# Conv-residual GRU kernel: staging buffers moved into the second x chunk, Toeplitz build done in one pass, weight split and first GRU step started earlier

A Trainium2 kernel in raw Bass, reviewed for correctness before it was run.

## The reference

~~~python
import numpy as np
import jax
import jax.numpy as jnp
def _softmax(x, axis=-1):
    return jax.nn.softmax(x, axis=axis)
def _gelu(x):
    return jax.nn.gelu(x, approximate=True)
def _silu(x):
    return jax.nn.silu(x)
def _sigmoid(x):
    return jax.nn.sigmoid(x)
def _layernorm(x, axis=-1, eps=1e-05):
    m = jnp.mean(x, axis=axis, keepdims=True)
    v = jnp.var(x, axis=axis, keepdims=True)
    return (x - m) / jnp.sqrt(v + eps)
def _scatter_add(tgt, idx, src, axis=0):
    return tgt.at[idx].add(src)
def _segment_sum(src, seg, n):
    return jax.ops.segment_sum(src, seg, n)
kernel_name = 'mk_cond_resid_d2_seqx_r4_56b5e0'
def setup_inputs(seed: int=0):
    np.random.seed(seed)
    _w = jnp.asarray
    def _rec_inputs():
        import jax
        import jax.numpy as jnp
        _rk = jax.random.key(seed)
        x = -0.000125 + 0.9999 * jax.random.normal(jax.random.fold_in(_rk, 1), (128, 64, 512), jnp.float32)
        _lenS = 64 - jax.random.randint(jax.random.fold_in(_rk, 7), (128,), 0, max(1, 64 // 4) + 1, jnp.int32)
        _lenS2 = 64 - jax.random.randint(jax.random.fold_in(_rk, 8), (128,), 0, max(1, 64 // 4) + 1, jnp.int32)
        cond_2048 = 0.000782532 + 0.100527 * jax.random.normal(jax.random.fold_in(_rk, 11), (128, 512), jnp.float32)
        return (x, cond_2048)
    x, cond_2048 = _rec_inputs()
    def _L0_cond_setup():
        import jax, jax.numpy as jnp
        import numpy as np
        key = jax.random.key(seed)
        k1, k2, k3 = jax.random.split(key, 3)
        B, L, D, K = (4, 1024, 512, 4)
        x = jax.random.normal(k1, (B, L, D), dtype=jnp.float32)
        w = jax.random.normal(k2, (K, 1, D), dtype=jnp.float32) * 0.1
        b = jax.random.normal(k3, (D,), dtype=jnp.float32) * 0.1
        return {'x': x, 'w': w, 'b': b}
    _L0_cond_all = _L0_cond_setup()
    _L0_cond_in = {k: v for k, v in _L0_cond_all.items() if k in ('b',)}
    del _L0_cond_all
    def _L1_cond_setup():
        import jax, jax.numpy as jnp
        import numpy as np
        B, T, D = (16, 128, 512)
        key = jax.random.key(seed)
        k0, k1, k2, k3 = jax.random.split(key, 4)
        scale = 1.0 / np.sqrt(D)
        return {'initial_state': jax.random.normal(k0, (B, D), jnp.float32), 'inputs': jax.random.normal(k1, (B, T, D), jnp.float32), 'W_ih': jax.random.normal(k2, (D, 3 * D), jnp.float32) * scale, 'W_hh': jax.random.normal(k3, (D, 3 * D), jnp.float32) * scale, 'b_ih': jnp.zeros((3 * D,), jnp.float32), 'b_hh': jnp.zeros((3 * D,), jnp.float32)}
    _L1_cond_all = _L1_cond_setup()
    _L1_cond_in = {k: v for k, v in _L1_cond_all.items() if k in ('W_ih', 'W_hh', 'b_ih', 'b_hh')}
    del _L1_cond_all
    return {'x': x, 'cond_2048': cond_2048, 'L0_cond_b': _L0_cond_in['b'], 'L1_cond_W_ih': _L1_cond_in['W_ih'], 'L1_cond_W_hh': _L1_cond_in['W_hh'], 'L1_cond_b_ih': _L1_cond_in['b_ih'], 'L1_cond_b_hh': _L1_cond_in['b_hh']}
def reference(x, cond_2048, L0_cond_b, L1_cond_W_ih, L1_cond_W_hh, L1_cond_b_ih, L1_cond_b_hh):
    import jax
    import jax.numpy as jnp
    def _L0_cond_ref(x, w, b):
        import jax, jax.numpy as jnp
        import numpy as np
        K = w.shape[0]
        D = x.shape[-1]
        y = jax.lax.conv_general_dilated(x, w, window_strides=(1,), padding=[(K - 1, 0)], feature_group_count=D, dimension_numbers=('NWC', 'WIO', 'NWC'))
        return y + b
    def _L1_cond_ref(initial_state, inputs, W_ih, W_hh, b_ih, b_hh):
        import jax, jax.numpy as jnp
        import numpy as np
        B, T, D = (16, 128, 512)
        def cell(h, x):
            gi = x @ W_ih + b_ih
            gh = h @ W_hh + b_hh
            i_r, i_z, i_n = jnp.split(gi, 3, axis=-1)
            h_r, h_z, h_n = jnp.split(gh, 3, axis=-1)
            r = jax.nn.sigmoid(i_r + h_r)
            z = jax.nn.sigmoid(i_z + h_z)
            n = jnp.tanh(i_n + r * h_n)
            h_new = (1.0 - z) * n + z * h
            return (h_new, h_new)
        xs = jnp.swapaxes(inputs, 0, 1)
        _, hs = jax.lax.scan(cell, initial_state, xs)
        return jnp.swapaxes(hs, 0, 1)
    x = x + _L0_cond_ref(x, cond_2048[:, None, :], L0_cond_b)
    x = x + _L1_cond_ref(cond_2048, x, L1_cond_W_ih, L1_cond_W_hh, L1_cond_b_ih, L1_cond_b_hh)
    return x
_drawn_inputs = setup_inputs
def setup_inputs(seed=0):
    import zlib
    import numpy as np
    out = dict(_drawn_inputs(seed))
    spreads = {'L1_cond_b_ih': (0.0, 0.1), 'L1_cond_b_hh': (0.0, 0.272)}
    factors = {}
    for name, (base, spread) in spreads.items():
        noise = np.random.default_rng([zlib.crc32(name.encode()), seed]).standard_normal(out[name].shape)
        drawn = base * np.exp(spread * noise) if base else spread * noise
        out[name] = jnp.asarray(drawn.astype(out[name].dtype))
    for name, factor in factors.items():
        out[name] = (out[name] * factor).astype(out[name].dtype)
    return out
~~~

## The kernel before

This version passed the check below.

~~~python
from contextlib import ExitStack
import concourse.bass as bass
from concourse import mybir
P = 128
F32 = mybir.dt.float32
F32R = mybir.dt.float32r
ALU = mybir.AluOpType
ACT = mybir.ActivationFunctionType
KW = 4
RING = 4
SLICE = 32
PIECE = 8
BANK = 512
def conv_residual_gru(
    nc: bass.Bass,
    x: bass.AP,
    taps: bass.AP,
    conv_b: bass.AP,
    w_ih: bass.AP,
    w_hh: bass.AP,
    b_ih: bass.AP,
    b_hh: bass.AP,
    out: bass.AP,
):
    B, T, D = x.shape
    K = taps.shape[0]
    NG = w_ih.shape[1]
    assert B == P and 2 * T == P and NG == 3 * D and D == 4 * P == BANK and K >= T and taps.shape[1] == D
    KB = D // P
    CH = D // (2 * P)
    GROUPS = P // SLICE
    PIECES = SLICE // PIECE
    NPIECE = CH * GROUPS * PIECES
    BPAIRS = BANK // P
    NBANK = CH * P // BPAIRS
    PBANKS = PIECE // BPAIRS
    STRIPS = P // SLICE
    def x_strip(k, q):
        c, g = k // 2, k % 2 * 2 + q // 2
        return c * 2 * P + q % 2 * P + g * SLICE
    R, Z, N = 0, D, 2 * D
    CHUNK_BANKS, GROUP_BANKS = NBANK // CH, NBANK // (CH * GROUPS)
    HALF_U = T // 2
    GCOLS = T * 2 * SLICE
    xres = nc.dram_tensor("xres", [GROUPS, B, T, 2 * SLICE], F32, kind="Internal").ap()
    top = [2048]
    def place(name, cols, dtype=F32, parts=P):
        t = nc.alloc_sbuf_tensor_at(name, [parts, cols], dtype, offset=top[0])
        top[0] += cols * KW
        return t
    x0_at = top[0]
    x_sb = [place(f"x_sb{c}", B * P) for c in range(CH)]
    x1_at = x0_at + B * P * KW
    toep1_at = top[0]
    top[0] += T * P * KW
    diag_at = top[0]
    diag = [place(f"diag{n}", PIECE * P) for n in range(2)]
    conv_bias = place("conv_bias", D)
    ident = place("ident", P + T)
    window = place("window", P + T, F32R)
    in_matrix = place("in_matrix", T)
    taps_at = top[0]
    taps_hi, taps_lo = (place(n, CH * P, F32R) for n in ("taps_hi", "taps_lo"))
    toep0_at = top[0]
    top[0] = toep1_at
    toep_span = place("toep_span", (toep0_at - toep1_at) // KW + T * P)
    to_toep0 = (toep0_at - toep1_at) // KW
    toep = [toep_span[:, to_toep0:to_toep0 + T * P], toep_span[:, 0:T * P]]
    stage_at = top[0]
    stage_odd = place("stage_odd", GCOLS)
    assert top[0] <= nc.SBUF_PARTITION_SIZE_BYTES - 64
    top[0] = toep1_at + HALF_U * P * KW
    stage_even = place("stage_even", GCOLS)
    assert top[0] <= diag_at
    top[0] = x0_at
    kept = place("kept", GROUPS * GCOLS)
    assert top[0] <= x1_at
    top[0] = stage_at
    taps_sb = place("taps_sb", CH * P)
    taps_plus = place("taps_plus", CH * P)
    lag0_row = place("lag0_row", 1)
    top[0] = taps_at
    h = place("h", D)
    assert top[0] <= toep0_at
    top[0] = toep0_at
    raw = [place(f"w_{name}_raw", KB * NG) for name in ("ih", "hh")]
    assert top[0] <= stage_at + GCOLS * KW
    top[0] = x1_at
    hi, lo = [], []
    for name in ("ih", "hh"):
        hi.append(place(f"w_{name}_hi", KB * NG, F32R))
        lo.append(place(f"w_{name}_lo", KB * NG, F32R))
    assert top[0] <= diag_at
    top[0] = diag_at
    hT_hi, hT_lo, xT_hi, xT_lo = (place(n, D, F32R) for n in ("hT_hi", "hT_lo", "xT_hi", "xT_lo"))
    xt = [place("xt0", D)]
    assert top[0] <= diag_at + (2 * PIECE * P + D) * KW
    top[0] = toep0_at
    xt += [place(f"xt{n}", D) for n in range(1, RING)]
    out_t = [place(f"out_t{n}", D) for n in range(RING)]
    pre_r, pre_z, r, z, n_gate = (place(n, D) for n in ("pre_r", "pre_z", "r", "z", "n_gate"))
    new_h, new_x, reset_h, pre_n = (place(n, D) for n in ("new_h", "new_x", "reset_h", "pre_n"))
    h_less_n = place("h_less_n", D)
    bias_ih, bias_hh = place("bias_ih", NG), place("bias_hh", NG)
    assert top[0] <= stage_at + GCOLS * KW
    def stage(g):
        if g >= GROUPS:
            return kept[:, (g - GROUPS) * GCOLS:(g - GROUPS + 1) * GCOLS]
        return (stage_odd if g % 2 else stage_even)[:, :]
    ctx = ExitStack()
    with ctx:
        bank = [ctx.enter_context(nc.psum_tensor(f"bank{n}", [P, BANK], F32)) for n in range(8)]
        ps_r, ps_z, ps_in, ps_hn, ps_xT, ps_hT = bank[:6]
        def sem(name):
            return ctx.enter_context(nc.semaphore(name))
        taps_loaded = sem("taps_loaded")
        lag0_row_set = sem("lag0_row_set")
        taps_plus_ready = sem("taps_plus_ready")
        taps_hi_ready = sem("taps_hi_ready")
        taps_lo_ready = sem("taps_lo_ready")
        window_ready = sem("window_ready")
        in_matrix_set = sem("in_matrix_set")
        x_loaded = [sem(f"x_loaded{c}") for c in range(CH)]
        shift_done = sem("shift_done")
        toep_even_ready = sem("toep_even_ready")
        toep_odd_ready = sem("toep_odd_ready")
        bias_loaded = sem("bias_loaded")
        diag_zeroed = sem("diag_zeroed")
        ident_set = sem("ident_set")
        diag_ready = sem("diag_ready")
        conv_done = sem("conv_done")
        stage_ready = sem("stage_ready")
        xres_stored = [sem(f"xres_stored{n}") for n in ("_even", "_odd")]
        raw_loaded = [sem(f"raw_loaded_{name}") for name in ("ih", "hh")]
        w_hi_ready = sem("w_hi_ready")
        w_lo_ready = sem("w_lo_ready")
        h0_loaded = sem("h0_loaded")
        gate_bias_loaded = sem("gate_bias_loaded")
        bias_rz_ready = sem("bias_rz_ready")
        xt_loaded = [sem(f"xt_loaded{n}") for n in range(RING)]
        xT_done = sem("xT_done")
        xT_hi_ready = sem("xT_hi_ready")
        xT_lo_ready = sem("xT_lo_ready")
        hT_done = sem("hT_done")
        hT_hi_ready = sem("hT_hi_ready")
        hT_lo_ready = sem("hT_lo_ready")
        gi_done = sem("gi_done")
        gh_r_done = sem("gh_r_done")
        gh_n_done = sem("gh_n_done")
        gh_z_done = sem("gh_z_done")
        new_x_ready = sem("new_x_ready")
        pre_r_ready = sem("pre_r_ready")
        r_ready = sem("r_ready")
        new_h_ready = sem("new_h_ready")
        reset_h_ready = sem("reset_h_ready")
        pre_n_ready = sem("pre_n_ready")
        n_ready = sem("n_ready")
        h_less_n_ready = sem("h_less_n_ready")
        pre_z_ready = sem("pre_z_ready")
        z_ready = sem("z_ready")
        z_part_ready = sem("z_part_ready")
        h_ready = sem("h_ready")
        out_ready = sem("out_ready")
        out_stored = [sem(f"out_stored{n}") for n in range(RING)]
        ROUNDS = T // RING
        assert T % RING == 0 and ROUNDS >= 3
        def rounds(eng, first, body):
            if first:
                for u in range(RING):
                    body(0, u)
            with eng.Fori(1 if first else 0, ROUNDS - 1) as i:
                for u in range(RING):
                    body(i, u)
            for u in range(RING):
                body(ROUNDS - 1, u)
        def last(i, u):
            return not isinstance(i, bass.RuntimeValue) and i == ROUNDS - 1 and u == RING - 1
        def thirds(k):
            return [slice(c, c + D) for c in range(k * NG, (k + 1) * NG, D)]
        block = ctx.enter_context(nc.Block())
        def shifts(late):
            return [(T + n if late else u, u) for n, u in enumerate(range(HALF_U if late else 0, T))]
        def to_toeplitz(copy, late, u):
            b = bank[u % 8]
            mask = in_matrix[:, u:u + 1]
            if late:
                return copy(toep[1][:, u * P:(u + 1) * P], b[:, 0:P], mask)
            if u >= HALF_U:
                return copy(toep[0][:, u * P:(u + 1) * P], b[:, P:2 * P], mask)
            both = toep_span[:, u * P:(u + 1) * P]
            both = bass.AP(both.tensor, both.offset, [both.ap[0], [to_toep0, CH], [1, P]])
            return copy(both, b[:, 0:CH * P].rearrange("p (c i) -> p c i", c=CH), mask)
        @block.sync
        def _(sp):
            def load_x(c, b0, b1):
                for half in range(2):
                    ch = (2 * c + half) * P
                    sp.dma_start(
                        x_sb[c][half * T:(half + 1) * T, b0 * P:b1 * P].rearrange("s (b i) -> s b i", i=P),
                        x[b0:b1, :, ch:ch + P].rearrange("b s i -> s b i"),
                    ).then_inc(x_loaded[c], 16)
            def store_group(g):
                sp.wait_ge(stage_ready, (g + 1) * GROUP_BANKS)
                sp.dma_start(xres[g].rearrange("b u e -> b (u e)"), stage(g)).then_inc(xres_stored[g % 2], 16)
            for c in range(CH):
                for half in range(2):
                    ch = (2 * c + half) * P
                    sp.dma_start(taps_sb[half * T:(half + 1) * T, (1 - c) * P:(2 - c) * P],
                                 taps[K - T:K, ch:ch + P]).then_inc(taps_loaded, 16)
            load_x(0, 0, B)
            load_x(1, 0, B // 2)
            store_group(0)
            store_group(1)
            store_group(2)
            load_x(1, B // 2, B)
            store_group(3)
            sp.wait_ge(diag_ready, NPIECE // CH)
            sp.wait_ge(xres_stored[1], 32)
            for which, w in enumerate((w_ih, w_hh)):
                for k in range(KB):
                    for q in range(STRIPS):
                        row = k * P + q * SLICE if which else x_strip(k, q)
                        sp.dma_start(raw[which][q * SLICE:(q + 1) * SLICE, k * NG:(k + 1) * NG],
                                     w[row:row + SLICE, :]).then_inc(raw_loaded[which], 16)
            def load_xt(u, back):
                sp.dma_start(
                    xt[u][:, 0:D // 2].rearrange("b (g o e) -> b g o e", g=GROUPS, o=1),
                    xres[:, :, bass.ds(back, 1), :].rearrange("g b o e -> b g o e"),
                ).then_inc(xt_loaded[u], 16)
                sp.dma_start(
                    xt[u][:, D // 2:D].rearrange("b (g e) -> b g e", g=GROUPS),
                    kept[:, :].rearrange("b (g u e) -> b g (u e)", g=GROUPS, u=T)[
                        :, :, bass.ds(back * (2 * SLICE), 2 * SLICE)],
                ).then_inc(xt_loaded[u], 16)
            sp.wait_ge(shift_done, T + HALF_U)
            sp.dma_start(h[:, :], taps).then_inc(h0_loaded, 16)
            sp.wait_ge(stage_ready, NBANK)
            load_xt(0, T - 1)
            sp.wait_ge(w_lo_ready, 2 * KB)
            for b, bias in ((b_ih, bias_ih), (b_hh, bias_hh)):
                sp.dma_start(bias[:, :], b.partition_broadcast(P)).then_inc(gate_bias_loaded, 16)
            for t in range(1, RING):
                load_xt(t, T - 1 - t)
            def step(i, u):
                sp.wait_ge(out_ready, i * RING + u + 1)
                t = i * RING + u
                sp.dma_start(out[:, bass.ds(t, 1), :].rearrange("b o d -> b (o d)"),
                             out_t[u][:, :]).then_inc(out_stored[u], 16)
                if isinstance(i, bass.RuntimeValue) or i < ROUNDS - 1:
                    load_xt(u, T - 1 - RING - u - i * RING)
            rounds(sp, False, step)
            for u in range(RING):
                sp.wait_ge(out_stored[u], 16 * ROUNDS)
        @block.gpsimd
        def _(pool):
            def ones_where(out, base, pattern):
                return nc.gpsimd.affine_select(out=out, in_=out, compare_op=ALU.not_equal, fill=1.0, base=base,
                                               pattern=pattern, channel_multiplier=1)
            nc.gpsimd.memset(lag0_row[:, :], 0.0).then_inc(lag0_row_set, 1)
            for n in range(2):
                pool.wait_ge(lag0_row_set, n + 1)
                ones_where(lag0_row[:, :], 1 - (n + 1) * T, [[0, 1]]).then_inc(lag0_row_set, 1)
            nc.gpsimd.memset(ident[:, :], 0.0).then_inc(ident_set, 1)
            pool.wait_ge(ident_set, 1)
            ones_where(ident[:, :], 0, [[-1, P + T]]).then_inc(ident_set, 1)
            nc.gpsimd.memset(in_matrix[:, :], 1.0).then_inc(in_matrix_set, 1)
            pool.wait_ge(in_matrix_set, 1)
            nc.gpsimd.affine_select(out=in_matrix[0:T, :], in_=in_matrix[0:T, :], compare_op=ALU.is_ge, fill=0.0,
                                    base=T - 1, pattern=[[-1, T]], channel_multiplier=-1).then_inc(in_matrix_set, 1)
            pool.wait_ge(in_matrix_set, 2)
            for n in range(2):
                nc.gpsimd.memset(diag[n][:, :], 0.0).then_inc(diag_zeroed, 1)
        @block.scalar
        def _(act):
            act.dma_start(conv_bias[:, :], conv_b.partition_broadcast(P)).then_inc(bias_loaded, 16)
            act.wait_ge(ident_set, 2)
            nc.scalar.activation(window[:, :], ident[:, :], ACT.Copy).then_inc(window_ready, 1)
            act.wait_ge(taps_plus_ready, 1)
            nc.scalar.activation(taps_hi[:, :], taps_plus[:, :], ACT.Copy).then_inc(taps_hi_ready, 1)
            act.wait_ge(in_matrix_set, 2)
            def shifted(late):
                for n, u in shifts(late):
                    if u % 2 == 0:
                        act.wait_ge(shift_done, n + 1)
                        to_toeplitz(lambda o, i, m: nc.scalar.activation(o, i, ACT.Identity, scale=m),
                                    late, u).then_inc(toep_even_ready, 1)
            shifted(False)
            act.wait_ge(diag_zeroed, 2)
            for p in range(NPIECE):
                c, i0 = p // (NPIECE // CH), p % (NPIECE // CH) * PIECE
                if p == NPIECE // CH:
                    act.wait_ge(xres_stored[0], 32)
                    shifted(True)
                if i0 == 0:
                    act.wait_ge(toep_even_ready, (T + c * HALF_U) // 2)
                    act.wait_ge(toep_odd_ready, (T + c * HALF_U) // 2)
                if p >= 2:
                    act.wait_ge(conv_done, (p - 1) * PBANKS)
                for half in range(2):
                    rows = slice(half * T, (half + 1) * T)
                    m = nc.scalar.activation(
                        diag[p % 2][rows, :].rearrange("s (i h u) -> s i h u", i=PIECE, h=2)[:, :, half, :],
                        toep[c][rows].rearrange("s (u i) -> s i u", u=T)[:, i0:i0 + PIECE, :], ACT.Copy)
                m.then_inc(diag_ready, 1)
            act.wait_ge(conv_done, NBANK)
            for which in range(2):
                act.wait_ge(raw_loaded[which], 16 * KB * STRIPS)
                for k in range(KB):
                    for cols in thirds(k):
                        m = nc.scalar.activation(hi[which][:, cols], raw[which][:, cols], ACT.Copy)
                        m.then_inc(w_hi_ready, 1)
                if which == 0:
                    act.wait_ge(hT_done, 1)
                    nc.scalar.activation(hT_hi[:, :], ps_hT[:, :], ACT.Copy).then_inc(hT_hi_ready, 1)
                    act.wait_ge(xT_done, 1)
                    nc.scalar.activation(xT_hi[:, :], ps_xT[:, :], ACT.Copy).then_inc(xT_hi_ready, 1)
            def step(i, u):
                t = i * RING + u
                act.wait_ge(pre_r_ready, t + 1)
                nc.scalar.activation(r[:, :], pre_r[:, :], ACT.Sigmoid).then_inc(r_ready, 1)
                if not last(i, u):
                    act.wait_ge(xT_done, t + 2)
                    nc.scalar.activation(xT_hi[:, :], ps_xT[:, :], ACT.Copy).then_inc(xT_hi_ready, 1)
                act.wait_ge(pre_n_ready, t + 1)
                nc.scalar.activation(n_gate[:, :], pre_n[:, :], ACT.Tanh).then_inc(n_ready, 1)
                act.wait_ge(pre_z_ready, t + 1)
                nc.scalar.activation(z[:, :], pre_z[:, :], ACT.Sigmoid).then_inc(z_ready, 1)
                if not last(i, u):
                    act.wait_ge(hT_done, t + 2)
                    nc.scalar.activation(hT_hi[:, :], ps_hT[:, :], ACT.Copy).then_inc(hT_hi_ready, 1)
            rounds(act, False, step)
        @block.vector
        def _(dve):
            dve.wait_ge(taps_loaded, 16 * 2 * CH)
            dve.wait_ge(lag0_row_set, 3)
            nc.vector.tensor_scalar(taps_plus[:, :], taps_sb[:, :], lag0_row[:, 0:1], None,
                                    ALU.add).then_inc(taps_plus_ready, 1)
            dve.wait_ge(taps_hi_ready, 1)
            nc.vector.tensor_tensor(taps_lo[:, :], taps_plus[:, :], taps_hi[:, :].bitcast(F32),
                                    ALU.subtract).then_inc(taps_lo_ready, 1)
            dve.wait_ge(in_matrix_set, 2)
            def shifted(late):
                for n, u in shifts(late):
                    if u % 2:
                        dve.wait_ge(shift_done, n + 1)
                        to_toeplitz(lambda o, i, m: nc.vector.tensor_scalar(o, i, m, None, ALU.mult),
                                    late, u).then_inc(toep_odd_ready, 1)
            shifted(False)
            dve.wait_ge(bias_loaded, 16)
            def low_part(lo_out, psum, hi_in, hi_ready, lo_ready, count):
                dve.wait_ge(hi_ready, count)
                nc.vector.tensor_tensor(lo_out[:, :], psum[:, :], hi_in[:, :].bitcast(F32),
                                        ALU.subtract).then_inc(lo_ready, 1)
            for m in range(NBANK):
                g, i0 = m // GROUP_BANKS, m % GROUP_BANKS * BPAIRS
                c = g // GROUPS
                if m == CHUNK_BANKS:
                    dve.wait_ge(xres_stored[0], 32)
                    shifted(True)
                dve.wait_ge(conv_done, m + 1)
                if i0 == 0 and g in (2, 3):
                    dve.wait_ge(xres_stored[g % 2], 16)
                i1 = (g % GROUPS) * SLICE + i0
                bias = conv_bias[:, c * 2 * P:(c + 1) * 2 * P].rearrange("b (h i) -> b i h", h=2)
                nc.vector.tensor_tensor(
                    stage(g).rearrange("b (u h i) -> b i h u", h=2, i=SLICE)[:, i0:i0 + BPAIRS],
                    bank[m % 8][:, :].rearrange("b (i h u) -> b i h u", i=BPAIRS, h=2),
                    bias[:, i1:i1 + BPAIRS, :].unsqueeze(3).to_broadcast([P, BPAIRS, 2, T]),
                    ALU.add,
                ).then_inc(stage_ready, 1)
            for which in range(2):
                for k in range(KB):
                    for n, cols in enumerate(thirds(k)):
                        dve.wait_ge(w_hi_ready, (which * KB + k) * 3 + n + 1)
                        m = nc.vector.tensor_tensor(lo[which][:, cols], raw[which][:, cols],
                                                    hi[which][:, cols].bitcast(F32), ALU.subtract)
                    m.then_inc(w_lo_ready, 1)
                if which == 0:
                    low_part(hT_lo, ps_hT, hT_hi, hT_hi_ready, hT_lo_ready, 1)
                    low_part(xT_lo, ps_xT, xT_hi, xT_hi_ready, xT_lo_ready, 1)
            dve.wait_ge(gate_bias_loaded, 32)
            nc.vector.tensor_tensor(bias_ih[:, 0:N], bias_ih[:, 0:N], bias_hh[:, 0:N],
                                    ALU.add).then_inc(bias_rz_ready, 1)
            dve.wait_ge(bias_rz_ready, 1)
            def step(i, u):
                t = i * RING + u
                dve.wait_ge(gi_done, t + 1)
                nc.vector.tensor_tensor(new_x[:, :], ps_in[:, :], bias_ih[:, N:NG], ALU.add).then_inc(new_x_ready, 1)
                dve.wait_ge(gh_r_done, t + 1)
                nc.vector.tensor_tensor(pre_r[:, :], ps_r[:, :], bias_ih[:, R:R + D], ALU.add).then_inc(pre_r_ready, 1)
                if not last(i, u):
                    low_part(xT_lo, ps_xT, xT_hi, xT_hi_ready, xT_lo_ready, t + 2)
                dve.wait_ge(gh_n_done, t + 1)
                nc.vector.tensor_tensor(new_h[:, :], ps_hn[:, :], bias_hh[:, N:NG], ALU.add).then_inc(new_h_ready, 1)
                dve.wait_ge(new_h_ready, t + 1)
                dve.wait_ge(r_ready, t + 1)
                nc.vector.tensor_tensor(reset_h[:, :], new_h[:, :], r[:, :], ALU.mult).then_inc(reset_h_ready, 1)
                dve.wait_ge(reset_h_ready, t + 1)
                nc.vector.tensor_tensor(pre_n[:, :], reset_h[:, :], new_x[:, :], ALU.add).then_inc(pre_n_ready, 1)
                dve.wait_ge(n_ready, t + 1)
                nc.vector.tensor_tensor(h_less_n[:, :], h[:, :], n_gate[:, :],
                                        ALU.subtract).then_inc(h_less_n_ready, 1)
                dve.wait_ge(gh_z_done, t + 1)
                nc.vector.tensor_tensor(pre_z[:, :], ps_z[:, :], bias_ih[:, Z:Z + D], ALU.add).then_inc(pre_z_ready, 1)
                dve.wait_ge(h_less_n_ready, t + 1)
                dve.wait_ge(z_ready, t + 1)
                nc.vector.tensor_tensor(h_less_n[:, :], z[:, :], h_less_n[:, :], ALU.mult).then_inc(z_part_ready, 1)
                dve.wait_ge(z_part_ready, t + 1)
                nc.vector.tensor_tensor(h[:, :], n_gate[:, :], h_less_n[:, :], ALU.add).then_inc(h_ready, 1)
                dve.wait_ge(h_ready, t + 1)
                if isinstance(i, bass.RuntimeValue) or i > 0:
                    dve.wait_ge(out_stored[u], 16 * i)
                for c in range(CH):
                    m = nc.vector.tensor_tensor(
                        out_t[u][:, c * 2 * P:(c + 1) * 2 * P].rearrange("b (h g i) -> b h g i", h=2, g=GROUPS),
                        xt[u][:, c * 2 * P:(c + 1) * 2 * P].rearrange("b (g h i) -> b h g i", h=2, g=GROUPS),
                        h[:, c * 2 * P:(c + 1) * 2 * P].rearrange("b (h g i) -> b h g i", h=2, g=GROUPS),
                        ALU.add)
                m.then_inc(out_ready, 1)
                if not last(i, u):
                    low_part(hT_lo, ps_hT, hT_hi, hT_hi_ready, hT_lo_ready, t + 2)
            dve.wait_ge(h0_loaded, 16)
            rounds(dve, True, step)
        @block.tensor
        def _(pe):
            pe.wait_ge(window_ready, 1)
            pe.wait_ge(taps_lo_ready, 1)
            def shift(late):
                for n, u in shifts(late):
                    if late:
                        if n == T:
                            pe.wait_ge(stage_ready, CHUNK_BANKS)
                        used = n - 8 if n >= T + 8 else 0
                    else:
                        used = n - 8
                    if used >= 0 and n >= 8 and not (late and n < T + 8):
                        ready = toep_odd_ready if u % 2 else toep_even_ready
                        pe.wait_ge(ready, used // 2 + 1)
                    for part in (taps_hi, taps_lo):
                        mm = nc.tensor.matmul(bank[u % 8][:, 0:CH * P], window[:, u:u + P], part[:, :],
                                              start=part is taps_hi, stop=part is taps_lo)
                    mm.then_inc(shift_done, 1)
            shift(False)
            pe.wait_ge(toep_even_ready, T // 2)
            pe.wait_ge(toep_odd_ready, T // 2)
            for p in range(NPIECE):
                c, i0 = p // (NPIECE // CH), p % (NPIECE // CH) * PIECE
                if p == NPIECE // CH:
                    shift(True)
                if i0 == 0:
                    pe.wait_ge(x_loaded[c], 64 if c else 32)
                pe.wait_ge(diag_ready, p + 1)
                for j in range(PIECE):
                    m = (p * PIECE + j) // BPAIRS
                    if j % BPAIRS == 0 and m >= 8:
                        pe.wait_ge(stage_ready, m - 7)
                    mm = nc.tensor.matmul(
                        bank[m % 8][:, j % BPAIRS * P:(j % BPAIRS + 1) * P],
                        x_sb[c][:, :].rearrange("s (b i) -> s i b", b=B)[:, i0 + j, :],
                        diag[p % 2][:, j * P:(j + 1) * P], start=True, stop=True)
                    if j % BPAIRS == BPAIRS - 1:
                        mm.then_inc(conv_done, 1)
            def transpose(psum, done, block_of):
                for k in range(KB):
                    mm = nc.tensor.transpose(psum[:, k * P:(k + 1) * P], block_of(k), ident[:, 0:P])
                mm.then_inc(done, 1)
            def h_block(k):
                return h[:, k * P:(k + 1) * P]
            def x_block(u):
                return lambda k: xt[u][:, k * P:(k + 1) * P]
            def block_product(psum, part_hi, part_lo, which, gate, k, start, stop):
                rows = slice(k * P, (k + 1) * P)
                cols = slice(k * NG + gate, k * NG + gate + D)
                for n, (a, w) in enumerate(((part_hi, hi), (part_hi, lo), (part_lo, hi))):
                    mm = nc.tensor.matmul(psum[:, :], a[:, rows], w[which][:, cols],
                                          start=start and n == 0, stop=stop and n == 2)
                return mm
            def product(psum, part_hi, part_lo, which, gate, start, stop):
                for k in range(KB):
                    mm = block_product(psum, part_hi, part_lo, which, gate, k,
                                       start and k == 0, stop and k == KB - 1)
                return mm
            def x_product(psum, gate, stop):
                return product(psum, xT_hi, xT_lo, 0, gate, True, stop)
            def h_product(psum, gate, start):
                return product(psum, hT_hi, hT_lo, 1, gate, start, True)
            pe.wait_ge(ident_set, 2)
            pe.wait_ge(h0_loaded, 16)
            pe.wait_ge(stage_ready, NBANK)
            transpose(ps_hT, hT_done, h_block)
            pe.wait_ge(xt_loaded[0], 32)
            transpose(ps_xT, xT_done, x_block(0))
            pe.wait_ge(xT_lo_ready, 1)
            for k in range(KB):
                pe.wait_ge(w_lo_ready, k + 1)
                for psum, gate, stop in ((ps_r, R, False), (ps_z, Z, False), (ps_in, N, True)):
                    mm = block_product(psum, xT_hi, xT_lo, 0, gate, k, k == 0, stop and k == KB - 1)
            mm.then_inc(gi_done, 1)
            pe.wait_ge(w_lo_ready, 2 * KB)
            def step(i, u):
                t = i * RING + u
                pe.wait_ge(hT_lo_ready, t + 1)
                h_product(ps_r, R, False).then_inc(gh_r_done, 1)
                if not last(i, u):
                    nxt = (u + 1) % RING
                    pe.wait_ge(xt_loaded[nxt], 32 * (i + (u + 1) // RING) + 32)
                    transpose(ps_xT, xT_done, x_block(nxt))
                h_product(ps_hn, N, True).then_inc(gh_n_done, 1)
                h_product(ps_z, Z, False).then_inc(gh_z_done, 1)
                if not last(i, u):
                    pe.wait_ge(xT_lo_ready, t + 2)
                    pe.wait_ge(pre_r_ready, t + 1)
                    x_product(ps_r, R, False)
                    pe.wait_ge(new_x_ready, t + 1)
                    x_product(ps_in, N, True)
                    pe.wait_ge(h_ready, t + 1)
                    transpose(ps_hT, hT_done, h_block)
                    pe.wait_ge(pre_z_ready, t + 1)
                    x_product(ps_z, Z, False).then_inc(gi_done, 1)
            rounds(pe, False, step)
_INS = ["x", "cond_2048", "L0_cond_b", "L1_cond_W_ih", "L1_cond_W_hh", "L1_cond_b_ih", "L1_cond_b_hh"]
_OUTS = [((128, 64, 512), "float32")]
def kernel(**inputs):
    import numpy as _np
    import concourse.bacc as _bacc
    from concourse import mybir as _mybir
    from concourse.bass_utils import run_bass_kernel_spmd as _run
    nc = _bacc.Bacc("TRN2", target_bir_lowering=False, num_devices=1, dynamic_dma_scratch_size=1024)
    arrays, args = {}, []
    for name in _INS:
        a = _np.ascontiguousarray(inputs[name])
        arrays[f"in_{name}_dram"] = a
        args.append(nc.dram_tensor(f"in_{name}_dram", a.shape, _mybir.dt.from_np(a.dtype), kind="ExternalInput").ap())
    for i, (shape, dtype) in enumerate(_OUTS):
        dt = _mybir.dt.from_np(_np.dtype(dtype))
        args.append(nc.dram_tensor(f"out_{i}_dram", shape, dt, kind="ExternalOutput").ap())
    conv_residual_gru(nc, *args)
    r = _run(nc, [arrays], core_ids=[0])
    return r.results[0]["out_0_dram"]
~~~

## The change

The change builds both Toeplitz matrices in one pass by taking the staging buffer out of the second matrix. Convolution groups 0 and 1 are staged in the two quarters of `x_sb[1]` that are loaded last, and each quarter is loaded once its store has drained. The recurrence starts earlier: the first step's second x half is copied on chip from `kept`, the x and h transposes are split into hi and lo after three weight blocks, and the recurrent weights are split in the order R, N, Z. The tensor engine then waits only for the gate it needs next.

~~~diff
--- before.py
+++ after.py
@@ -39,9 +39,8 @@
         c, g = k // 2, k % 2 * 2 + q // 2
         return c * 2 * P + q % 2 * P + g * SLICE
     R, Z, N = 0, D, 2 * D
     CHUNK_BANKS, GROUP_BANKS = NBANK // CH, NBANK // (CH * GROUPS)
-    HALF_U = T // 2
     GCOLS = T * 2 * SLICE
     xres = nc.dram_tensor("xres", [GROUPS, B, T, 2 * SLICE], F32, kind="Internal").ap()
     top = [2048]
     def place(name, cols, dtype=F32, parts=P):
@@ -66,13 +65,16 @@
     toep_span = place("toep_span", (toep0_at - toep1_at) // KW + T * P)
     to_toep0 = (toep0_at - toep1_at) // KW
     toep = [toep_span[:, to_toep0:to_toep0 + T * P], toep_span[:, 0:T * P]]
     stage_at = top[0]
-    stage_odd = place("stage_odd", GCOLS)
+    stages = [place("stage0", GCOLS)]
     assert top[0] <= nc.SBUF_PARTITION_SIZE_BYTES - 64
-    top[0] = toep1_at + HALF_U * P * KW
-    stage_even = place("stage_even", GCOLS)
-    assert top[0] <= diag_at
+    QUARTER = B // 4
+    assert QUARTER * P == GCOLS
+    top[0] = x1_at + 2 * GCOLS * KW
+    stages += [place(f"stage{n}", GCOLS) for n in (1, 2)]
+    assert top[0] == toep1_at
+    STAGE_OF = (1, 2, 0, 0)
     top[0] = x0_at
     kept = place("kept", GROUPS * GCOLS)
     assert top[0] <= x1_at
     top[0] = stage_at
@@ -105,9 +107,9 @@
     assert top[0] <= stage_at + GCOLS * KW
     def stage(g):
         if g >= GROUPS:
             return kept[:, (g - GROUPS) * GCOLS:(g - GROUPS + 1) * GCOLS]
-        return (stage_odd if g % 2 else stage_even)[:, :]
+        return stages[STAGE_OF[g]][:, :]
     ctx = ExitStack()
     with ctx:
         bank = [ctx.enter_context(nc.psum_tensor(f"bank{n}", [P, BANK], F32)) for n in range(8)]
         ps_r, ps_z, ps_in, ps_hn, ps_xT, ps_hT = bank[:6]
@@ -129,13 +131,14 @@
         ident_set = sem("ident_set")
         diag_ready = sem("diag_ready")
         conv_done = sem("conv_done")
         stage_ready = sem("stage_ready")
-        xres_stored = [sem(f"xres_stored{n}") for n in ("_even", "_odd")]
+        xres_stored = [sem(f"xres_stored{g}") for g in range(GROUPS)]
         raw_loaded = [sem(f"raw_loaded_{name}") for name in ("ih", "hh")]
         w_hi_ready = sem("w_hi_ready")
         w_lo_ready = sem("w_lo_ready")
         h0_loaded = sem("h0_loaded")
+        x0_kept_ready = sem("x0_kept_ready")
         gate_bias_loaded = sem("gate_bias_loaded")
         bias_rz_ready = sem("bias_rz_ready")
         xt_loaded = [sem(f"xt_loaded{n}") for n in range(RING)]
         xT_done = sem("xT_done")
@@ -174,23 +177,17 @@
             for u in range(RING):
                 body(ROUNDS - 1, u)
         def last(i, u):
             return not isinstance(i, bass.RuntimeValue) and i == ROUNDS - 1 and u == RING - 1
-        def thirds(k):
-            return [slice(c, c + D) for c in range(k * NG, (k + 1) * NG, D)]
+        def split_order(which):
+            parts = [(k, g) for k in range(KB) for g in (R, Z, N)] if which == 0 else \
+                    [(k, g) for g in (R, N, Z) for k in range(KB)]
+            return [slice(k * NG + g, k * NG + g + D) for k, g in parts]
         block = ctx.enter_context(nc.Block())
-        def shifts(late):
-            return [(T + n if late else u, u) for n, u in enumerate(range(HALF_U if late else 0, T))]
-        def to_toeplitz(copy, late, u):
-            b = bank[u % 8]
-            mask = in_matrix[:, u:u + 1]
-            if late:
-                return copy(toep[1][:, u * P:(u + 1) * P], b[:, 0:P], mask)
-            if u >= HALF_U:
-                return copy(toep[0][:, u * P:(u + 1) * P], b[:, P:2 * P], mask)
-            both = toep_span[:, u * P:(u + 1) * P]
-            both = bass.AP(both.tensor, both.offset, [both.ap[0], [to_toep0, CH], [1, P]])
-            return copy(both, b[:, 0:CH * P].rearrange("p (c i) -> p c i", c=CH), mask)
+        def to_toeplitz(copy, u):
+            first = toep_span[:, u * P:(u + 1) * P]
+            both = bass.AP(first.tensor, first.offset, [first.ap[0], [to_toep0, CH], [1, P]])
+            return copy(both, bank[u % 8][:, 0:CH * P].rearrange("p (c i) -> p c i", c=CH), in_matrix[:, u:u + 1])
         @block.sync
         def _(sp):
             def load_x(c, b0, b1):
                 for half in range(2):
@@ -200,44 +197,48 @@
                         x[b0:b1, :, ch:ch + P].rearrange("b s i -> s b i"),
                     ).then_inc(x_loaded[c], 16)
             def store_group(g):
                 sp.wait_ge(stage_ready, (g + 1) * GROUP_BANKS)
-                sp.dma_start(xres[g].rearrange("b u e -> b (u e)"), stage(g)).then_inc(xres_stored[g % 2], 16)
+                sp.dma_start(xres[g].rearrange("b u e -> b (u e)"), stage(g)).then_inc(xres_stored[g], 16)
             for c in range(CH):
                 for half in range(2):
                     ch = (2 * c + half) * P
                     sp.dma_start(taps_sb[half * T:(half + 1) * T, (1 - c) * P:(2 - c) * P],
                                  taps[K - T:K, ch:ch + P]).then_inc(taps_loaded, 16)
             load_x(0, 0, B)
-            load_x(1, 0, B // 2)
+            load_x(1, 0, 2 * QUARTER)
             store_group(0)
             store_group(1)
+            sp.wait_ge(xres_stored[0], 16)
+            load_x(1, 2 * QUARTER, 3 * QUARTER)
             store_group(2)
-            load_x(1, B // 2, B)
+            sp.wait_ge(xres_stored[1], 16)
+            load_x(1, 3 * QUARTER, B)
             store_group(3)
+            def load_xt_chunk0(u, back):
+                sp.dma_start(
+                    xt[u][:, 0:D // 2].rearrange("b (g o e) -> b g o e", g=GROUPS, o=1),
+                    xres[:, :, bass.ds(back, 1), :].rearrange("g b o e -> b g o e"),
+                ).then_inc(xt_loaded[u], 16)
             sp.wait_ge(diag_ready, NPIECE // CH)
-            sp.wait_ge(xres_stored[1], 32)
+            sp.wait_ge(xres_stored[3], 16)
             for which, w in enumerate((w_ih, w_hh)):
                 for k in range(KB):
                     for q in range(STRIPS):
                         row = k * P + q * SLICE if which else x_strip(k, q)
                         sp.dma_start(raw[which][q * SLICE:(q + 1) * SLICE, k * NG:(k + 1) * NG],
                                      w[row:row + SLICE, :]).then_inc(raw_loaded[which], 16)
             def load_xt(u, back):
-                sp.dma_start(
-                    xt[u][:, 0:D // 2].rearrange("b (g o e) -> b g o e", g=GROUPS, o=1),
-                    xres[:, :, bass.ds(back, 1), :].rearrange("g b o e -> b g o e"),
-                ).then_inc(xt_loaded[u], 16)
+                load_xt_chunk0(u, back)
                 sp.dma_start(
                     xt[u][:, D // 2:D].rearrange("b (g e) -> b g e", g=GROUPS),
                     kept[:, :].rearrange("b (g u e) -> b g (u e)", g=GROUPS, u=T)[
                         :, :, bass.ds(back * (2 * SLICE), 2 * SLICE)],
                 ).then_inc(xt_loaded[u], 16)
-            sp.wait_ge(shift_done, T + HALF_U)
             sp.dma_start(h[:, :], taps).then_inc(h0_loaded, 16)
-            sp.wait_ge(stage_ready, NBANK)
-            load_xt(0, T - 1)
-            sp.wait_ge(w_lo_ready, 2 * KB)
+            sp.wait_ge(conv_done, NBANK)
+            load_xt_chunk0(0, T - 1)
+            sp.wait_ge(w_lo_ready, 2 * KB * 3)
             for b, bias in ((b_ih, bias_ih), (b_hh, bias_hh)):
                 sp.dma_start(bias[:, :], b.partition_broadcast(P)).then_inc(gate_bias_loaded, 16)
             for t in range(1, RING):
                 load_xt(t, T - 1 - t)
@@ -277,24 +278,18 @@
             nc.scalar.activation(window[:, :], ident[:, :], ACT.Copy).then_inc(window_ready, 1)
             act.wait_ge(taps_plus_ready, 1)
             nc.scalar.activation(taps_hi[:, :], taps_plus[:, :], ACT.Copy).then_inc(taps_hi_ready, 1)
             act.wait_ge(in_matrix_set, 2)
-            def shifted(late):
-                for n, u in shifts(late):
-                    if u % 2 == 0:
-                        act.wait_ge(shift_done, n + 1)
-                        to_toeplitz(lambda o, i, m: nc.scalar.activation(o, i, ACT.Identity, scale=m),
-                                    late, u).then_inc(toep_even_ready, 1)
-            shifted(False)
+            for u in range(0, T, 2):
+                act.wait_ge(shift_done, u + 1)
+                to_toeplitz(lambda o, i, m: nc.scalar.activation(o, i, ACT.Identity, scale=m),
+                            u).then_inc(toep_even_ready, 1)
             act.wait_ge(diag_zeroed, 2)
             for p in range(NPIECE):
                 c, i0 = p // (NPIECE // CH), p % (NPIECE // CH) * PIECE
-                if p == NPIECE // CH:
-                    act.wait_ge(xres_stored[0], 32)
-                    shifted(True)
-                if i0 == 0:
-                    act.wait_ge(toep_even_ready, (T + c * HALF_U) // 2)
-                    act.wait_ge(toep_odd_ready, (T + c * HALF_U) // 2)
+                if p == 0:
+                    act.wait_ge(toep_even_ready, T // 2)
+                    act.wait_ge(toep_odd_ready, T // 2)
                 if p >= 2:
                     act.wait_ge(conv_done, (p - 1) * PBANKS)
                 for half in range(2):
                     rows = slice(half * T, (half + 1) * T)
@@ -304,17 +299,15 @@
                 m.then_inc(diag_ready, 1)
             act.wait_ge(conv_done, NBANK)
             for which in range(2):
                 act.wait_ge(raw_loaded[which], 16 * KB * STRIPS)
-                for k in range(KB):
-                    for cols in thirds(k):
-                        m = nc.scalar.activation(hi[which][:, cols], raw[which][:, cols], ACT.Copy)
-                        m.then_inc(w_hi_ready, 1)
-                if which == 0:
-                    act.wait_ge(hT_done, 1)
-                    nc.scalar.activation(hT_hi[:, :], ps_hT[:, :], ACT.Copy).then_inc(hT_hi_ready, 1)
-                    act.wait_ge(xT_done, 1)
-                    nc.scalar.activation(xT_hi[:, :], ps_xT[:, :], ACT.Copy).then_inc(xT_hi_ready, 1)
+                for n, cols in enumerate(split_order(which)):
+                    nc.scalar.activation(hi[which][:, cols], raw[which][:, cols], ACT.Copy).then_inc(w_hi_ready, 1)
+                    if which == 0 and n == 2:
+                        act.wait_ge(xT_done, 1)
+                        nc.scalar.activation(xT_hi[:, :], ps_xT[:, :], ACT.Copy).then_inc(xT_hi_ready, 1)
+                        act.wait_ge(hT_done, 1)
+                        nc.scalar.activation(hT_hi[:, :], ps_hT[:, :], ACT.Copy).then_inc(hT_hi_ready, 1)
             def step(i, u):
                 t = i * RING + u
                 act.wait_ge(pre_r_ready, t + 1)
                 nc.scalar.activation(r[:, :], pre_r[:, :], ACT.Sigmoid).then_inc(r_ready, 1)
@@ -338,47 +331,43 @@
             dve.wait_ge(taps_hi_ready, 1)
             nc.vector.tensor_tensor(taps_lo[:, :], taps_plus[:, :], taps_hi[:, :].bitcast(F32),
                                     ALU.subtract).then_inc(taps_lo_ready, 1)
             dve.wait_ge(in_matrix_set, 2)
-            def shifted(late):
-                for n, u in shifts(late):
-                    if u % 2:
-                        dve.wait_ge(shift_done, n + 1)
-                        to_toeplitz(lambda o, i, m: nc.vector.tensor_scalar(o, i, m, None, ALU.mult),
-                                    late, u).then_inc(toep_odd_ready, 1)
-            shifted(False)
+            for u in range(1, T, 2):
+                dve.wait_ge(shift_done, u + 1)
+                to_toeplitz(lambda o, i, m: nc.vector.tensor_scalar(o, i, m, None, ALU.mult),
+                            u).then_inc(toep_odd_ready, 1)
             dve.wait_ge(bias_loaded, 16)
             def low_part(lo_out, psum, hi_in, hi_ready, lo_ready, count):
                 dve.wait_ge(hi_ready, count)
                 nc.vector.tensor_tensor(lo_out[:, :], psum[:, :], hi_in[:, :].bitcast(F32),
                                         ALU.subtract).then_inc(lo_ready, 1)
             for m in range(NBANK):
                 g, i0 = m // GROUP_BANKS, m % GROUP_BANKS * BPAIRS
                 c = g // GROUPS
-                if m == CHUNK_BANKS:
-                    dve.wait_ge(xres_stored[0], 32)
-                    shifted(True)
                 dve.wait_ge(conv_done, m + 1)
-                if i0 == 0 and g in (2, 3):
-                    dve.wait_ge(xres_stored[g % 2], 16)
+                if i0 == 0 and g == 3:
+                    dve.wait_ge(xres_stored[2], 16)
                 i1 = (g % GROUPS) * SLICE + i0
                 bias = conv_bias[:, c * 2 * P:(c + 1) * 2 * P].rearrange("b (h i) -> b i h", h=2)
                 nc.vector.tensor_tensor(
                     stage(g).rearrange("b (u h i) -> b i h u", h=2, i=SLICE)[:, i0:i0 + BPAIRS],
                     bank[m % 8][:, :].rearrange("b (i h u) -> b i h u", i=BPAIRS, h=2),
                     bias[:, i1:i1 + BPAIRS, :].unsqueeze(3).to_broadcast([P, BPAIRS, 2, T]),
                     ALU.add,
                 ).then_inc(stage_ready, 1)
+            nc.vector.tensor_copy(
+                xt[0][:, D // 2:D].rearrange("b (g e) -> b g e", g=GROUPS),
+                kept[:, :].rearrange("b (g u e) -> b g u e", g=GROUPS, u=T)[:, :, T - 1, :],
+            ).then_inc(x0_kept_ready, 1)
             for which in range(2):
-                for k in range(KB):
-                    for n, cols in enumerate(thirds(k)):
-                        dve.wait_ge(w_hi_ready, (which * KB + k) * 3 + n + 1)
-                        m = nc.vector.tensor_tensor(lo[which][:, cols], raw[which][:, cols],
-                                                    hi[which][:, cols].bitcast(F32), ALU.subtract)
-                    m.then_inc(w_lo_ready, 1)
-                if which == 0:
-                    low_part(hT_lo, ps_hT, hT_hi, hT_hi_ready, hT_lo_ready, 1)
-                    low_part(xT_lo, ps_xT, xT_hi, xT_hi_ready, xT_lo_ready, 1)
+                for n, cols in enumerate(split_order(which)):
+                    dve.wait_ge(w_hi_ready, which * KB * 3 + n + 1)
+                    nc.vector.tensor_tensor(lo[which][:, cols], raw[which][:, cols], hi[which][:, cols].bitcast(F32),
+                                            ALU.subtract).then_inc(w_lo_ready, 1)
+                    if which == 0 and n == 2:
+                        low_part(xT_lo, ps_xT, xT_hi, xT_hi_ready, xT_lo_ready, 1)
+                        low_part(hT_lo, ps_hT, hT_hi, hT_hi_ready, hT_lo_ready, 1)
             dve.wait_ge(gate_bias_loaded, 32)
             nc.vector.tensor_tensor(bias_ih[:, 0:N], bias_ih[:, 0:N], bias_hh[:, 0:N],
                                     ALU.add).then_inc(bias_rz_ready, 1)
             dve.wait_ge(bias_rz_ready, 1)
@@ -424,32 +413,21 @@
         @block.tensor
         def _(pe):
             pe.wait_ge(window_ready, 1)
             pe.wait_ge(taps_lo_ready, 1)
-            def shift(late):
-                for n, u in shifts(late):
-                    if late:
-                        if n == T:
-                            pe.wait_ge(stage_ready, CHUNK_BANKS)
-                        used = n - 8 if n >= T + 8 else 0
-                    else:
-                        used = n - 8
-                    if used >= 0 and n >= 8 and not (late and n < T + 8):
-                        ready = toep_odd_ready if u % 2 else toep_even_ready
-                        pe.wait_ge(ready, used // 2 + 1)
-                    for part in (taps_hi, taps_lo):
-                        mm = nc.tensor.matmul(bank[u % 8][:, 0:CH * P], window[:, u:u + P], part[:, :],
-                                              start=part is taps_hi, stop=part is taps_lo)
-                    mm.then_inc(shift_done, 1)
-            shift(False)
+            for u in range(T):
+                if u >= 8:
+                    pe.wait_ge(toep_odd_ready if u % 2 else toep_even_ready, (u - 8) // 2 + 1)
+                for part in (taps_hi, taps_lo):
+                    mm = nc.tensor.matmul(bank[u % 8][:, 0:CH * P], window[:, u:u + P], part[:, :],
+                                          start=part is taps_hi, stop=part is taps_lo)
+                mm.then_inc(shift_done, 1)
             pe.wait_ge(toep_even_ready, T // 2)
             pe.wait_ge(toep_odd_ready, T // 2)
             for p in range(NPIECE):
                 c, i0 = p // (NPIECE // CH), p % (NPIECE // CH) * PIECE
-                if p == NPIECE // CH:
-                    shift(True)
                 if i0 == 0:
-                    pe.wait_ge(x_loaded[c], 64 if c else 32)
+                    pe.wait_ge(x_loaded[c], 16 * 6 if c else 16 * 2)
                 pe.wait_ge(diag_ready, p + 1)
                 for j in range(PIECE):
                     m = (p * PIECE + j) // BPAIRS
                     if j % BPAIRS == 0 and m >= 8:
@@ -486,27 +464,33 @@
                 return product(psum, hT_hi, hT_lo, 1, gate, start, True)
             pe.wait_ge(ident_set, 2)
             pe.wait_ge(h0_loaded, 16)
             pe.wait_ge(stage_ready, NBANK)
+            pe.wait_ge(xt_loaded[0], 16)
+            pe.wait_ge(x0_kept_ready, 1)
+            transpose(ps_xT, xT_done, x_block(0))
             transpose(ps_hT, hT_done, h_block)
-            pe.wait_ge(xt_loaded[0], 32)
-            transpose(ps_xT, xT_done, x_block(0))
             pe.wait_ge(xT_lo_ready, 1)
             for k in range(KB):
-                pe.wait_ge(w_lo_ready, k + 1)
+                pe.wait_ge(w_lo_ready, 3 * (k + 1))
                 for psum, gate, stop in ((ps_r, R, False), (ps_z, Z, False), (ps_in, N, True)):
                     mm = block_product(psum, xT_hi, xT_lo, 0, gate, k, k == 0, stop and k == KB - 1)
             mm.then_inc(gi_done, 1)
-            pe.wait_ge(w_lo_ready, 2 * KB)
+            def weights_ready(i, u, gate):
+                if not isinstance(i, bass.RuntimeValue) and i == 0 and u == 0:
+                    pe.wait_ge(w_lo_ready, KB * (3 + (R, N, Z).index(gate) + 1))
             def step(i, u):
                 t = i * RING + u
                 pe.wait_ge(hT_lo_ready, t + 1)
+                weights_ready(i, u, R)
                 h_product(ps_r, R, False).then_inc(gh_r_done, 1)
                 if not last(i, u):
                     nxt = (u + 1) % RING
-                    pe.wait_ge(xt_loaded[nxt], 32 * (i + (u + 1) // RING) + 32)
+                    pe.wait_ge(xt_loaded[nxt], 32 * i + 48 if nxt == 0 else 32 * i + 32)
                     transpose(ps_xT, xT_done, x_block(nxt))
+                weights_ready(i, u, N)
                 h_product(ps_hn, N, True).then_inc(gh_n_done, 1)
+                weights_ready(i, u, Z)
                 h_product(ps_z, Z, False).then_inc(gh_z_done, 1)
                 if not last(i, u):
                     pe.wait_ge(xT_lo_ready, t + 2)
                     pe.wait_ge(pre_r_ready, t + 1)
@@ -516,9 +500,9 @@
                     pe.wait_ge(h_ready, t + 1)
                     transpose(ps_hT, hT_done, h_block)
                     pe.wait_ge(pre_z_ready, t + 1)
                     x_product(ps_z, Z, False).then_inc(gi_done, 1)
-            rounds(pe, False, step)
+            rounds(pe, True, step)
 _INS = ["x", "cond_2048", "L0_cond_b", "L1_cond_W_ih", "L1_cond_W_hh", "L1_cond_b_ih", "L1_cond_b_hh"]
 _OUTS = [((128, 64, 512), "float32")]
 def kernel(**inputs):
     import numpy as _np
~~~

## The check

The check is the build for the chip, then a run in the instruction-level simulator with its race detector on. The run must end, and the outputs must be finite and agree with the reference within bounds. The ways it can end:

A. it passes
B. a data race: two accesses to the same memory (SBUF, PSUM or DRAM) that nothing orders, a PSUM bank conflict among them
C. a semaphore race: a wait that different increments can meet, or an increment or clear that is not ordered with a wait and can change what the wait sees
D. deadlock or hang: instructions wait on each other for ever, whether the build finds the cycle, the simulator stops, or the run times out
E. NaN or inf turns up in an output or on the way
F. wrong values: finite, but they differ from the reference by more than the check allows
G. a read of memory that was never written or still holds another tile's data, or an access out of bounds
H. the build refuses the kernel: no space, an operand or instruction that the hardware rules do not allow, or a check of the builder such as low-precision accumulation
I. the chip stops the program with an error

## The review, before the run

**Layout.** `x_sb[1]` covers bytes 67584–133120, `toep[1]` 133120–165888, the diag buffers 165888–174080, `conv_bias` 174080–176128 and `toep[0]` 179968–212736. `stage0` covers 212736–229120. `stage1` and `stage2` are exactly quarters 2 and 3 of `x_sb[1]`, and both new asserts hold.

**Staging reuse.**
- Quarter 2 is loaded after `sp.wait_ge(xres_stored[0], 16)` and quarter 3 after `xres_stored[1]`.
- `stage0` serves groups 2 and 3, and DVE waits for `xres_stored[2]` before group 3.
- Six DMAs raise `x_loaded[1]` to 96, which matches `16 * 6`.
- There is no cycle: group 0–3 evacuation needs only chunk 0 matmuls and earlier stores.

**Toeplitz pass.**
- At u=8 PE waits for one even copy and at u=9 for one odd copy, so bank reuse is guarded.
- The dropped `shift_done` wait before loading `h` over `taps_hi`/`taps_lo` is covered. The chain is shift_done, toep_*_ready, ACT's wait, then `diag_ready` ≥ 16.

**Weights.**
- Each matrix gives 12 `w_lo_ready` increments.
- The input product waits for 3, 6, 9 and 12. R, N and Z wait for 16, 20 and 24. SP waits for 24.
- All of these agree with `split_order`.
- `raw` overwrites `toep[0]` and `stage0` only after `diag_ready` 16 and `xres_stored[3]`. `xres_stored[2]` is implied through DVE and `stage_ready`.

**xt counts.** Slot 0 receives 16 first and then 32 per reload, so `32 * i + 48` is right. The other slots use `32 * i + 32`. PE peels round 0, so `weights_ready` sees a Python integer.

**xt[0] first half.** It overlays `conv_bias[:, 0:256]`, which is read only for m < 32. SP has passed `stage_ready` 32 and `conv_done` 64, so the DMA is safe.

**PSUM.** `ps_xT` is bank 4 and `ps_hT` is bank 5. PE waits for `stage_ready` 64 before writing them. ACT and DVE reads of each are chained by `*_hi_ready`.

**xt[0] second half: the least trusted place.** Right after the evacuation loop, DVE issues `nc.vector.tensor_copy(xt[0][:, D // 2:D]..., kept[...][:, :, T - 1, :])`.
- `kept` was written by DVE itself in groups 4–7.
- The m=63 instruction writes group 7, i0=28..31, both halves and all 64 u. That includes u=T-1, and the very next DVE instruction reads those elements.
- There is no `dve.wait_ge(stage_ready, NBANK)` between them.
- DVE's last wait is `conv_done` 64. Through PE's `stage_ready >= m-7`, that proves only 56 evacuations complete, so m=56..63, all of group 7, are unordered against the copy.
- The replaced DMA path did have `sp.wait_ge(stage_ready, NBANK)`. PE's later wait on `stage_ready` orders PE, not the copy.

Program order on one engine is not enough here. The Trainium skill's VectorE page (DVE Perf Modes) states that DVE's pipeline drain does not make a same-engine read-after-write safe, and reports a stale tail measured for a `tensor_copy` following its producer.

The rest of the kernel follows that rule everywhere:
- DVE waits on its own `new_h_ready`, `reset_h_ready`, `z_part_ready`, `h_ready` and `bias_rz_ready`.
- ACT waits on its own `toep_even_ready`.
- Pool waits on `ident_set` and `lag0_row_set`.

No other same-engine read-after-write lacks a wait. A race detector that demanded those waits should report this pair on `kept`. The copy also overwrites `conv_bias[:, 256:512]`, which the same evacuations read. The fix is `dve.wait_ge(stage_ready, NBANK)` before the copy.

**Numerics and shapes.** The copy is [128, 4, 64] on both sides. Its layout matches `load_xt` with `back = T-1`. In-order simulated execution would give right values, so a value error is unlikely.

Chances: A 10%, B 83%, C 2%, D 1%, E 0.5%, F 1%, G 1%, H 1%, I 0.5%.

Forecast: B

## The result

The version failed with a data race.

~~~text
RaceCondition: Single-core race (core 0)
READ(kept_63) without proper synchronization with prior op WRITE(kept_63) which is DVE instruction #91, but this READ is only synchronized with DVE instructions through #90.
Prior Instruction I-774 : DVE TensorTensor wait:S[conv_done]>=57 out=[dt.float32@kept_63_set+12288:[[16384, 128], [1, 4], [32, 2], [64, 64]]] in=[dt.float32@bank0_set:[[512, 128], [1, 512]], dt.float32@conv_bias_53_set+352:[[512, 128], [1, 4], [128, 2], [0, 64]]] op=AluOpType.add  update:S[stage_ready]++1
Current Instruction I-789 : DVE TensorCopy out=[dt.float32@xt0_78_set+256:[[512, 128], [1, 256]]] in=[dt.float32@kept_63_set+4032:[[16384, 128], [4096, 4], [1, 64]]]  update:S[x0_kept_ready]++1
~~~

## The repair

A later version passed the same check. Against the failing version:

~~~diff
--- before.py
+++ after.py
@@ -39,7 +39,7 @@
         c, g = k // 2, k % 2 * 2 + q // 2
         return c * 2 * P + q % 2 * P + g * SLICE
     R, Z, N = 0, D, 2 * D
-    CHUNK_BANKS, GROUP_BANKS = NBANK // CH, NBANK // (CH * GROUPS)
+    GROUP_BANKS = NBANK // (CH * GROUPS)
     GCOLS = T * 2 * SLICE
     xres = nc.dram_tensor("xres", [GROUPS, B, T, 2 * SLICE], F32, kind="Internal").ap()
     top = [2048]
@@ -355,6 +355,7 @@
                     bias[:, i1:i1 + BPAIRS, :].unsqueeze(3).to_broadcast([P, BPAIRS, 2, T]),
                     ALU.add,
                 ).then_inc(stage_ready, 1)
+            dve.wait_ge(stage_ready, NBANK)
             nc.vector.tensor_copy(
                 xt[0][:, D // 2:D].rearrange("b (g e) -> b g e", g=GROUPS),
                 kept[:, :].rearrange("b (g u e) -> b g u e", g=GROUPS, u=T)[:, :, T - 1, :],
~~~

## Which parts matter

Each of these was run through the same check:

- only the part of the repair at lines 42 to 42 (from `CHUNK_BANKS, GROUP_BANKS = NBANK // CH, NBANK // (CH * GROUPS)`) of the failing version: failed with a data race, as before
- only the part of the repair at lines 358 to 358 (from `nc.vector.tensor_copy(`) of the failing version: passed the check

## Why

The fault is one same-engine read that waits for nothing. After the evacuation loop, the vector engine issues `nc.vector.tensor_copy(` from `kept[:, :].rearrange("b (g u e) -> b g u e", g=GROUPS, u=T)[:, :, T - 1, :]` into the second half of `xt[0]`. The groups it reads, 4 to 7, were written into `kept` by the same engine in that loop. Each evacuation raises `stage_ready`, but the vector engine does not wait on it before the copy.

The order that reaches furthest is what the engine knows through the tensor engine.
- The last wait before the copy is `dve.wait_ge(conv_done, m + 1)` at m = 63, so 64.
- Before it fills bank m, the tensor engine runs `pe.wait_ge(stage_ready, m - 7)`, which is 56 at m = 63.
- So `conv_done` 64 proves evacuations m = 0 to 55 complete. Those from m = 56 on are unproved. With `GROUP_BANKS` 8, m = 56 to 63 is all of group 7.

The message agrees number by number.
- The vector engine runs two tap instructions and 32 odd Toeplitz copies before the loop. Evacuation m = 0 is therefore #35, m = 55 is #90 and m = 56 is #91. The tool names #91 as the unordered write and says the read is synchronized "through #90".
- The write waits for `conv_done` at 57, which is m + 1 for m = 56.
- Its output starts at `kept` + 12288, which is 3 × 4096: group 7, i0 = 0. Its last axis covers all 64 u.
- The read starts at 4032, which is 63 × 64, and steps 4096 four times. Its fourth block begins at 16320, inside that write.
- The copy's line carries no wait at all.

The version before loaded this data with a DMA from `kept` that came after `sp.wait_ge(stage_ready, NBANK)`. The change moved the read onto the vector engine, and that order was not carried along.

The repair adds `dve.wait_ge(stage_ready, NBANK)` before the copy. There are 64 evacuations with one increment each, so 64 means that all have completed. This orders the data itself and does not merely quiet the check. The run with that part alone passed. The other part removes the name `CHUNK_BANKS`, which nothing used any more; alone it failed as before, so it has nothing to do with the fault.

One point is open. The copy's destination, `xt[0][:, D // 2:D]`, lies on `conv_bias[:, 256:512]`, which the same eight evacuations read. The tool reported only the pair on `kept`, so the runs do not show whether it would also have objected to this overwrite. The added wait orders it too.

## On a chip

Possibly, but it is not shown here. The Trainium skill's "VectorE: DVE Perf Modes" page reports that the drain does not make a same-engine read-after-write safe: a `tensor_copy` of the tail its predecessor had just written read stale data, while one intervening instruction removed the effect. By that measurement the pair the tool named, with seven evacuations in between, is the lesser risk; the copy directly after m = 63 could pick up old `x_sb[0]` values in a few channels of the first step's x, which would reach the output and the hidden state as finite wrong numbers.

## The review in hindsight

The review chose the right letter and the right lines. The deciding step was to ask what the vector engine's last wait proves: "that proves only 56 evacuations complete, so m=56..63, all of group 7, are unordered against the copy". The tool's #90 and #91 fall on exactly that boundary. Comparing with the replaced path, which had `sp.wait_ge(stage_ready, NBANK)`, confirmed that an order had been lost, and the proposed fix is the line the repair added.

It illustrated the hazard with the m = 63 write, the direct predecessor, while the tool names the first unproved write, m = 56. The range it gave covers both. Its statement that in-order simulated execution would give right values was not tested by any run here.

## What to carry to other kernels

When a copy moves from a DMA queue to the compute engine that produced its source, carry over the wait the DMA had; program order on the vector engine does not replace it. To see what an engine really knows, follow its last wait through the other engine: here, with eight banks in rotation and each bank refilled after the evacuation eight before it, the last wait left the final eight writes unproved at loop exit. Look first at the instruction straight after a pipelined loop that reads what the loop wrote.
